# A change to a kernel

A Trainium2 kernel in raw Bass. Each change is traced through the code before it is run; then its result is given, and at the end why.

## The inputs

The reference program's inputs, by name, type and shape:

~~~text
x: float32 [1250, 768]
src: int32 [41250]
dst: int32 [41250]
L0_gnn_Wsrc: float32 [2, 768, 768]
L0_gnn_bsrc: float32 [2, 768]
L0_gnn_Wdst: float32 [2, 768, 768]
L0_gnn_bdst: float32 [2, 768]
L0_gnn_attn: float32 [2, 8, 96]
L0_gnn_ln_w: float32 [2, 768]
L0_gnn_ln_b: float32 [2, 768]
L0_gnn_on_w: float32 [768]
L0_gnn_on_b: float32 [768]
L0_mix_W_qkv: float32 [768, 2304]
L0_mix_b_qkv: float32 [2304]
L0_mix_W_out: float32 [768, 768]
L0_mix_b_out: float32 [768]
L0_ffn_in_weight: float32 [384, 768]
L0_ffn_in_bias: float32 [384]
L0_ffn_out_weight: float32 [384, 768]
~~~

## The kernel

This version passes the check below. Parts that the changes do not touch are left out, as marked.

~~~python
from contextlib import ExitStack, contextmanager
import concourse.bass as bass
from concourse import mybir
F32, BF16, I32 = mybir.dt.float32, mybir.dt.bfloat16, mybir.dt.int32
ALU, ACT, AX = mybir.AluOpType, mybir.ActivationFunctionType, mybir.AxisListType
P = 128
N, D, E = 1250, 768, 41250
LAYERS, H = 2, 8
HD = D // H
NT = -(-N // P)
FULL = N // P
LAST = N - FULL * P
KC = D // P
HALF = D // 2
HK = P // H
HW = HD + 1
QUAD = 4
# ... lines 18 to 21 left out
G = 4
ME = G * P
TILE_BITS = 7
UNROLL = 4
S = 32
QS = P // S
QS_BITS = 2
NS = NT * QS
TILES = (E + NS * (P - 1)) // P
NM = -(-TILES // G)
# ... lines 32 to 37 left out
BANK = 512
# ... lines 39 to 50 left out
class Link:
    def __init__(self, engine, sem, at=0):
        self.engine, self.sem, self.at = engine, sem, at
    def __call__(self, instruction):
        self.at = self.at + 1
        instruction.then_inc(self.sem, 1)
        self.engine.wait_ge(self.sem, self.at)
def allocator(nc, ctx):
    def sb(name, shape, dtype=F32):
        return ctx.enter_context(nc.sbuf_tensor(name, shape, dtype))
# ... lines 61 to 116 left out
        for _ in range(ROOT_STEPS):
# ... lines 118 to 135 left out
def sort_edges(src, dst, nc, iota_p, src_pad, dst_pad, unsorted, src_raw, dst_raw, **_):
    C = RAW // ME
    with nc.If(nc.values_load(unsorted[0:1, 0:1], min_val=0, max_val=E) > 0):
        with ExitStack() as ctx:
# ... lines 140 to 143 left out
            row_i, row, junk = sb("so_row_i", [P, ME], I32), sb("so_row", [P, ME]), sb("so_junk", [P, ME])
# ... lines 145 to 149 left out
            ps = ctx.enter_context(nc.psum_tensor("so_ps", [P, G], F32))
# ... lines 151 to 240 left out
        at = j * NM
# ... lines 242 to 247 left out
EARLY = NT - LATE
def persistent(nc, sb):
    def dram(name, shape, dtype=F32):
        return nc.dram_tensor(name, shape, dtype).ap()
    return dict(
# ... lines 253 to 265 left out
        block_of=sb("block_of", [1, NM * G], I32),
# ... lines 267 to 282 left out
def by_head(ap):
    return ap.rearrange("p (g h r) -> p h g r", h=H, r=QUAD)
BANKS = 4
# ... lines 286 to 288 left out
TAIL = 3
JOINED, ALONE = ((0, 1), (2, 3)), (4, 5)
LOOPS = (NM - TAIL) // UNROLL
# ... lines 292 to 294 left out
def places_of(nc, engine, places, m, macros, count=NS):
    return nc.values_load_multi_w_load_instructions(places[0:1, bass.ds(m * G, macros * G)], engines=(engine,), min_val=0, max_val=count - 1,
                                                    skip_runtime_bounds_check_because="a count of the blocks before the last one, or a spare one")[1]
def macro(i, k):
    return i * UNROLL + k, k % UNROLL, i + k // UNROLL
AT_SIGNALS = ("cleared", "index_ready", "index_seen", "place_ready", "turned_done", "bent", "heads_done", "scanned", "raised", "dropped",
              "turned_back", "weights_ready", "lined_ready", "spread_ready", "totalled", "added", "firsts", "merge_ready", "merged",
              "merge_seen", "joined", "linear_ready")
def attend_signals(nc):
    return [nc.alloc_semaphore("at_" + s) for s in (*AT_SIGNALS, *(f"{s}{b}" for s in ("local_loaded", "flags_loaded", "gathered") for b in range(UNROLL)))]
class Ahead:
    def __init__(self, nc, sb):
        self.room = sb("ah_room", [P, 2 * G * TX])
        self.w_src, self.w_loaded = self.room[:, 0:KC * D].rearrange("p (c n) -> p c n", c=KC), nc.alloc_semaphore("ah_w_loaded")
# ... lines 309 to 311 left out
        self.attn_rows, self.attn_size, self.attn_sign = sb("ah_attn_rows", [KC, P]), sb("ah_attn_size", [P, KC]), sb("ah_attn_sign", [P, KC])
        self.cont_b, self.ends = sb("ah_cont_b", [P, 1], BF16), sb("ah_ends", [P, 2])
        self.pair_sign, self.sign_mask = sb("ah_pair_sign", [P, KC]), sb("ah_sign_mask", [P, KC, H])
def attend(layer, ahead, sums, table, local_rows, run_flags, src_index, dst_local, first_dst, still_first, block_of, sum_of,
           iota_row, split_of, ident, head_rows, quarter_mask, dst_rows, sems, nc, **_):
    with ExitStack() as ctx:
        def sb(name, shape, dtype=F32):
            return ctx.enter_context(nc.sbuf_tensor(f"{name}_{layer}", shape, dtype))
        def psum(name):
            return ctx.enter_context(nc.psum_tensor(f"{name}_{layer}", [P, BANK], F32))
# ... lines 322 to 338 left out
        turned = [psum(f"at_turned{c}") for c in range(BANKS)]
        heads = psum("at_heads")
# ... lines 341 to 352 left out
        with nc.Block() as block:
# ... lines 354 to 375 left out
            def _(pool):
                def gather(m, b, paced=True):
                    pool.wait_ge(index_ready, m + 1)
                    for j in range(G):
# ... lines 380 to 384 left out
                        pool.indirect_dma_start(rows[b][:, j, :], None, table,
                                                bass.IndirectOffsetOnAxis(index[b][:, j:j + 1], 0)).then_inc(gathered[b], 16)
# ... lines 387 to 393 left out
                for b in range(UNROLL):
                    pool.wait_ge(gathered[b], landed(layer, b, len(range(b, NM, UNROLL))))
            @block.scalar
            def _(act):
                def bend(m, b, c, first=False):
# ... lines 399 to 401 left out
                    act.activation(relu[c][:], turned[chunk(b, c)][:], ACT.Relu, scale=attn_size[:, c:c + 1]).then_inc(bent, 1)
# ... lines 403 to 411 left out
                def factors(m, b):
                    act.wait_ge(turned_back, 2 * m + 2)
                    for j in range(G):
                        act.activation(factor[b % 2][:, j, :], back[:, P + j * HH:P + (j + 1) * HH], ACT.Exp,
                                       scale=first_dst[:, bass.ds(m * G + j, 1)]).then_inc(weights_ready, 1)
                def slot(turn, head, first=False, fresh=False):
                    if turn:
                        bend(turn[0], turn[1], 0, first)
                        bend(turn[0], turn[1], 1, first)
                    if head:
                        weights(head[0])
                        drops(head[0], head[1])
                    if turn:
                        bend(turn[0], turn[1], 2, first)
                        bend(turn[0], turn[1], 3, first)
                        bend(turn[0], turn[1], 4, first)
                    if head:
                        factors(head[0], head[1])
                    if turn:
                        bend(turn[0], turn[1], 5, first)
# ... lines 432 to 444 left out
            def _(pe):
# ... lines 446 to 489 left out
                def messages(m, b, pair):
                    if pair == 0:
                        spread_there = count(m + 1)
                        pe.wait_ge(spread_ready, spread_there)
                    for j in (2 * pair, 2 * pair + 1):
                        for h in range(H):
                            last = pe.matmul(part(j)[h % HM * S:(h % HM + 1) * S, h // HM, :], spread[:, j, h, :],
                                             rows[b][:, j, :].rearrange("p (g h r) -> p h g r", h=H, r=QUAD)[:, h], start=True, stop=True)
# ... lines 498 to 508 stand in the diff
                        turn_chunk(*turn, at, 0)
                        turn_chunk(*turn, at, 1)
# ... lines 511 to 534 stand in the diff
            @block.vector
            def _(dve):
                def build_place(m, b, round):
                    dve.wait_ge(local_loaded[b], 16 * (round + 1))
                    dve.tensor_scalar(place[b][:], place[b][:], split_of[0:SP_ROWS], None, ALU.is_equal).then_inc(place_ready, 1)
                def line_up(m, fresh):
# ... lines 541 to 548 left out
                def scan_left(m, b, round):
# ... lines 550 to 552 left out
                    dve.tensor_tensor_scan(left[b % 2][:], flags[b][:, 0, :], heads[:, 0:P], left[(b + 1) % 2][:, P - 1:P],
# ... lines 554 to 557 left out
                def shift(m):
                    dve.wait_ge(scanned, m * SCANS + (SCANS + 2))
                    dve.tensor_tensor(shifted[:], heads[:, 0:P], right[:], ALU.subtract).then_inc(scanned, 1)
                def first_maximum(m):
                    dve.scalar_tensor_tensor(first_max[:], right[:, 0:1], still_first[:, bass.ds(m, 1)], first_max[:], ALU.add, ALU.max).then_inc(scanned, 1)
                def spread_out(m, b):
                    dve.wait_ge(lined_ready, m + 1)
                    dve.wait_ge(weights_ready, m * EXPS + (EXPS + 1))
                    dve.tensor_tensor(spread[:], lined[:].unsqueeze(2).broadcast_to([P, G, H, S]),
                                      weight[:].rearrange("p (j h) -> p j h", j=G).unsqueeze(3).broadcast_to([P, G, H, S]), ALU.mult).then_inc(spread_ready, 1)
# ... lines 568 to 576 left out
                def line_linear(m, b, round, fresh):
                    dve.wait_ge(gathered[b], landed(layer, b, round + 1))
                    if not fresh:
                        dve.wait_ge(turned_done, m * KC)
                    dve.tensor_copy(linear[:, :, 0:H], rows[b][:, :, D + 1::QUAD]).then_inc(linear_ready, 1)
                def copy_index(m, b):
                    dve.tensor_copy(index[b][:], rows_of(src_index, m)).then_inc(index_ready, 1)
                def slot(head, message, turn=None, after=None, fresh=False, more=False):
                    if message:
                        at = places_of(nc, mybir.EngineType.DVE, sum_of, message[0], 1, NS + G - 1)
                    if head:
                        line_up(head[0], fresh)
                        join(head[0])
                    if message:
                        for j in range(G // 2):
                            add_total(message[0], message[1], j, at)
                    if more:
                        dve.wait_ge(totalled, message[0] * 2 + 2)
                        copy_index(message[0] + UNROLL, message[1])
                    if head:
                        scan_left(*head)
                        scan_right(head[0], head[1])
                        shift(head[0])
                        first_maximum(head[0])
                    if message:
                        for j in range(G // 2, G):
                            add_total(message[0], message[1], j, at)
                    if after:
                        build_place(*after)
                    if turn:
                        line_linear(*turn, head is None)
                    if head:
                        spread_out(head[0], head[1])
# ... lines 610 to 711 left out
def load_and_mix(keep, lists, first_ps, turn_bias, query_products, query_exp, take_query, bias_turned, x, src, dst, W_qkv, b_qkv, nodes_t, kv, wq, q_bias, wq_loaded, q_bias_loaded, nc, nodes, ident, iota_p, node_of, split_of, iota_row,
                 row_valid, head_mask, head_rows, quarter_mask, src_pad, dst_pad, unsorted, **_):
    with ExitStack() as ctx:
# ... lines 715 to 722 left out
        here, after, falls = sb("mx_here", [EP, ER]), sb("mx_after", [EP, ER]), sb("mx_falls", [EP, ER])
# ... lines 724 to 726 left out
        turned = first_ps[:].rearrange("p b n -> p (b n)")
# ... lines 728 to 738 left out
        w_loaded = [keep([f"mx_w_loaded{s}{half}" for half in range(2)]) for s in range(2)]
# ... lines 740 to 966 left out
ROWS = 4
def mix_queries_out_and_index(keep, lists, first_ps, room, query, query_products, query_exp, take_query, q_done, q_ready, ahead, Wsrc, W_qkv, kv, wq, wq_loaded, out_loads, x, dst, w_out, out_bias, offset, out_loaded, mixed_t, x_mix, late_mixed, nc, ident, iota_p, node_of, split_of, iota_row, src_index,
                      dst_local, first_dst, still_first, block_of, sum_of, src_pad, dst_pad, local_rows, global_rows, run_flags, block_list, **_):
    with ExitStack() as ctx:
# ... lines 971 to 974 left out
        before = sb("ix_before", [1, 1])
# ... lines 976 to 985 left out
        row, same, near, diff = (sb("ix_" + s, [1, NM, G]) for s in ("row", "same", "near", "diff"))
        spare = sb("ix_spare", [1, G])
        runs = sb("ix_runs", [P, COLS, 2, P], BF16)
        banks = ctx.enter_context(nc.psum_tensor("mx_banks", [P, 6, BANK], F32))
        num_ps, den_ps = ([banks[:, 2 * k + b, :] for b in range(2)] for k in range(2))
        out_ps, ps = [banks[:, 4:6, :], first_ps[:]], banks[:, 0:3, :]
# ... lines 992 to 1000 left out
        gathered = nc.alloc_semaphore("ix_gathered")
        with nc.Block() as block:
# ... lines 1003 to 1118 left out
            def _(dve):
# ... lines 1120 to 1127 left out
                def add_tile(t):
                    dve.wait_ge(x_loaded[t % ROWS], 16 * (t // ROWS + 1))
                    row = total[t % ROWS]
                    step(dve.tensor_tensor(row, row, out_bias[:], ALU.add))
                    dve.wait_ge(done, t + 1)
                    halves = row.rearrange("p (s d) -> p s d", s=2)
# ... lines 1134 to 1223 left out
def mix(keep, ahead, sums, Wsrc, x, src, dst, W_qkv, b_qkv, W_out, b_out, on_b, k):
    nc = k["nc"]
    with ExitStack() as ctx:
# ... lines 1227 to 1230 left out
        first_ps = ctx.enter_context(nc.psum_tensor("mx_first_ps", [P, 2, BANK], F32))
# ... lines 1232 to 1271 left out
class RowNorms:
    def __init__(self, nc, sb, name, parts, kinds):
        self.exponent, self.order, self.rooted = sb(name + "_exponent", [P, kinds * max(n for _, n in parts)]), nc.alloc_semaphore(name + "_order"), nc.alloc_semaphore(name + "_rooted")
# ... lines 1275 to 1296 left out
    def ready(self, engine, t, kind=0):
        engine.wait_ge(self.rooted, self.part_of(t) * self.kinds + kind + 1)
    def scales(self, step, part, kind=0):
# ... lines 1300 to 1305 left out
class Settle:
    def __init__(self, nc, sb, psum, name, layer, sums, nodes, ident, ln_w, ln_b, norms, spare_ps=None, spared=0):
        self.spare_ps, self.spared = spare_ps, spared
        self.norms, self.parts = norms, norms.parts
        self.layer, self.sums, self.nodes, self.ident, self.ln_w, self.ln_b = layer, sums, nodes, ident, ln_w, ln_b
# ... lines 1311 to 1315 left out
        self.moved_ps = psum
        (self.loaded, self.moved, self.order, self.averaged, self.below, self.exp_done, self.lifted, self.settled, self.centred, self.squared,
         self.shrunk, self.finished) = (nc.alloc_semaphore(f"{name}_{s}") for s in (
# ... lines 1319 to 1321 left out
    def load(self, sp):
        sp.dma_start(self.gain[:], self.ln_w[self.layer:self.layer + 1, :].broadcast_to([P, D])).then_inc(self.loaded, 16)
        sp.dma_start(self.offset[:], self.ln_b[self.layer:self.layer + 1, :].broadcast_to([P, D])).then_inc(self.loaded, 16)
# ... lines 1325 to 1333 left out
    def heads(self, ap):
# ... lines 1335 to 1381 left out
assert sum(n for _, n in TURN_PARTS) == NT
PAIR_TILES, ALONE_TILES = tuple((t, t + 1) for t in range(0, NT - 2, 2)), (NT - 2, NT - 1)
SOURCE_ORDER = (*ALONE_TILES, *(t for one, two in PAIR_TILES for t in (two, one)))
DEST_ORDER = (*(t for one, two in PAIR_TILES for t in (two, one)), *ALONE_TILES)
PIECES, STEPS = 7, 8
HALF_C = KC // 2
class Halves:
    def __init__(self, nc, sb, name, dst_rows, node_t, banks):
        slots = dst_rows[:].rearrange("p s d -> p (s d)").bitcast(F32).rearrange("p (q t x) -> p q t x", q=QS, t=NT)
        self.node_t, self.banks = node_t, banks
        chunks = [slots[:, q, t, :] for t in range(NT - 4) for q in range(2)]
        spare = [slots[:, q, t, :] for t in range(NT - 4, NT - 2) for q in range(2)] + [slots[:, q, t, :] for t in ALONE_TILES for q in range(QS)]
        self.w_sums = [[side[n * HALF_C:(n + 1) * HALF_C] for n in range(4)] for side in (chunks, spare)]
        self.node_sums = [[slots[:, q, t, :].rearrange("p (c n) -> p c n", c=HALF_C) for t, q in ((two, 2), (two, 3), (one, 2), (one, 3))]
# ... lines 1396 to 1414 stand in the diff
        s1, s2, s3, s4 = self.node_sums[pair]
        step(dve.tensor_tensor(s1, two[:, 0], two[:, 1], ALU.add))
        step(dve.tensor_tensor(s2, s1, one[:, 0], ALU.subtract))
        step(dve.tensor_tensor(s3, one[:, 0], two[:, 0], ALU.subtract))
        step(dve.tensor_tensor(s4, one[:, 1], s2, ALU.subtract))
        dve.sem_inc(self.nodes_summed, 1)
    def multiply(self, pe, side, pair, w):
        k = side * len(PAIR_TILES) + pair
        a, b, d, e = self.banks[k % 2]
        one, two = (self.node_t[t] for t in PAIR_TILES[pair])
        s1, s2, s3, s4 = ([each[:, c] for c in range(HALF_C)] for each in self.node_sums[pair])
        t1, t2, t3, t4 = self.w_sums[side]
        x11, x12, x21, x22 = ([x[:, half, c] for c in range(HALF_C)] for x in (one, two) for half in range(2))
        w11, w21 = ([w[:, half * HALF_C + c, 0:HALF] for c in range(HALF_C)] for half in range(2))
        w22 = [w[:, HALF_C + c, HALF:] for c in range(HALF_C)]
        def piece(into, left, right):
            for c in range(HALF_C):
                last = pe.matmul(into, left[c], right[c], start=c == 0, stop=c == HALF_C - 1)
            last.then_inc(self.piece_done, 1)
        if k > 1:
            pe.wait_ge(self.piece_taken, STEPS * (k - 1))
        piece(a, x11, w11)
        pe.wait_ge(self.w_summed, side + 1)
        pe.wait_ge(self.nodes_summed, pair + 1)
        piece(b, s2, t2)
        piece(d, s1, t1)
        pe.wait_ge(self.piece_taken, STEPS * k + 1)
        piece(a, x12, w21)
        pe.wait_ge(self.piece_taken, STEPS * k + 2)
        piece(b, s3, t3)
        piece(e, x22, t4)
        pe.wait_ge(self.piece_taken, STEPS * k + 5)
        piece(d, s4, w22)
    def opening(self, step, side, pair, offset):
        dve, k = step.engine, side * len(PAIR_TILES) + pair
        a, b, d, e = self.banks[k % 2]
        dve.wait_ge(self.piece_done, PIECES * k + 1)
        step(dve.tensor_tensor(self.first[:], a, offset[:, HALF:], ALU.add))
        dve.sem_inc(self.piece_taken, 1)
        dve.wait_ge(self.piece_done, PIECES * k + 2)
        step(dve.tensor_tensor(self.second[:], b, self.first[:], ALU.add))
        dve.sem_inc(self.piece_taken, 1)
    def middle(self, step, side, pair, row_one, row_two):
# ... lines 1458 to 1460 left out
        dve.wait_ge(self.piece_done, PIECES * k + 4)
        step(dve.tensor_tensor(half_of(row_one, 0), by_rows(a), by_rows(self.first[:]), ALU.add))
        dve.sem_inc(self.piece_taken, 1)
        dve.wait_ge(self.piece_done, PIECES * k + 5)
        step(dve.tensor_tensor(self.third[:], b, self.second[:], ALU.add))
        dve.sem_inc(self.piece_taken, 1)
        step(dve.tensor_tensor(half_of(row_two, 1), by_rows(d), by_rows(self.third[:]), ALU.add))
        step(dve.tensor_tensor(self.second[:], d, self.second[:], ALU.add))
        dve.sem_inc(self.piece_taken, 1)
        step(dve.tensor_tensor(self.third[:], self.third[:], self.apart[:], ALU.add))
        dve.sem_inc(self.piece_taken, 1)
    def closing_two(self, step, side, pair, row_two):
        dve, k = step.engine, side * len(PAIR_TILES) + pair
        dve.wait_ge(self.piece_done, PIECES * k + 6)
        step(dve.tensor_tensor(half_of(row_two, 0), by_rows(self.banks[k % 2][3]), by_rows(self.third[:]), ALU.add))
        dve.sem_inc(self.piece_taken, 1)
    def closing_one(self, step, side, pair, row_one):
        dve, k = step.engine, side * len(PAIR_TILES) + pair
        dve.wait_ge(self.piece_done, PIECES * k + 7)
        step(dve.tensor_tensor(half_of(row_one, 1), by_rows(self.banks[k % 2][2]), by_rows(self.second[:]), ALU.add))
        dve.sem_inc(self.piece_taken, 1)
# ... lines 1482 to 1487 left out
def heads_half(ap, half):
    return ap.rearrange("p (g x) -> p g x", x=H * QUAD)[:, :, half * H * QUAD // 2:(half + 1) * H * QUAD // 2]
def turnover(layer, ahead, Wsrc, bsrc, Wdst, bdst, attn, ln_w, ln_b, sums, dst_rows, worn, index_ready, place_ready, local_loaded, gathered, nc, ident, split_of, local_rows, nodes, table, head_mask,
             src_index, run_flags, global_rows, **_):
    with ExitStack() as ctx:
        sb = allocator(nc, ctx)
        name = f"pr{layer}"
        room = sums[:].rearrange("p s d -> p (s d)")[:, 0:KC * D]
        w_src, bias = ahead.w_src, [sb(f"{name}_b{s}", [P, D]) for s in range(2)]
        if layer:
            w_dst = room.rearrange("p (c n) -> p c n", c=KC)
            slots = dst_rows[:].rearrange("p s d -> p (s d)").bitcast(F32).rearrange("p (q t c n) -> p q t c n", q=QS, t=NT, n=P)
            node_t = [slots[:, 0:2, t] for t in range(NT)]
        else:
            w_dst = sb(name + "_w_dst", [P, KC, D])[:]
            node_t = [turned_nodes(sums)[:, :, t * P:(t + 1) * P].rearrange("p (q c) n -> p q c n", q=2) for t in range(NT)]
        attn_lin, prod = sb(name + "_attn_lin", [P, D]), sb(name + "_prod", [P, D])
        src_row = [ahead.room[:, KC * D + b * TX:KC * D + (b + 1) * TX] for b in range(2)]
        parts = [sb(f"{name}_parts{b}", [P, SPLIT, D], BF16) for b in range(2)]
        turned = ctx.enter_context(nc.psum_tensor(name + "_turned", [P, 2 * BANK], F32))
        ps = [ctx.enter_context(nc.psum_tensor(f"{name}_ps{b}", [P, 2, BANK], F32)) for b in range(2)]
        moved_ps = ctx.enter_context(nc.psum_tensor(name + "_moved_ps", [P, 2, BANK], F32))
        (dst_w_loaded, attn_loaded, attn_ready, bias_loaded, turned_done, node_t_ready, product_done, product_taken, row_ready, order,
         split_ready, split_done, ones_made) = (nc.alloc_semaphore(f"{name}_{s}") for s in (
             "dst_w_loaded", "attn_loaded", "attn_ready", "bias_loaded", "turned_done", "node_t_ready", "product_done",
             "product_taken", "row_ready", "order", "split_ready", "split_done", "ones_made"))
        row_stored, parts_moved = ([nc.alloc_semaphore(f"{name}_{s}{b}") for b in range(2)] for s in ("row_stored", "parts_moved"))
# ... lines 1515 to 1525 stand in the diff
        held = KC * D if layer else NT * D
# ... lines 1527 to 1538 stand in the diff
                    settle.norms.scales(step, turn)
                if settle:
# ... lines 1541 to 1549 stand in the diff
                    for k, at in enumerate((first, last)):
                        pool.dma_start(ahead.ends[quarter, k:k + 1], global_rows[at:at + 1].rearrange("(o e) -> o e", o=1).broadcast_to([S, 1])).then_inc(ends_loaded, 16)
                if settle:
                    for turn in range(2, TURNS - 1):
                        scale(turn)
# ... lines 1555 to 1559 left out
                if halves:
                    pool.wait_ge(halves.piece_done, PIECES * len(PAIR_TILES))
                else:
                    pool.wait_ge(product_done, 2 * NT)
                pool.wait_ge(index_ready, UNROLL)
                for b in range(2):
                    for j in range(G):
                        pool.sem_inc(rest_cleared, 1)
                        pool.indirect_dma_start(ahead.rows[b][:, j, :], None, table,
                                                bass.IndirectOffsetOnAxis(ahead.index[b][:, j:j + 1], 0)).then_inc(gathered[b], 16)
# ... lines 1570 to 1572 left out
                else:
                    for pair, tiles in enumerate(PAIR_TILES):
                        pool.wait_ge(halves.piece_done, PIECES * (len(PAIR_TILES) + pair + 1))
                        for t in tiles:
                            pool.memset(turned_nodes(sums)[:, :, t * P:(t + 1) * P], 0.0).then_inc(sums_cleared, 1)
                    for n, t in enumerate(ALONE_TILES):
                        pool.wait_ge(product_done, 2 * (len(ALONE_TILES) + n + 1))
                        pool.memset(turned_nodes(sums)[:, :, t * P:(t + 1) * P], 0.0).then_inc(sums_cleared, 1)
            @block.sync
            def _(sp):
                def load_w(into, w, loaded):
                    sp.dma_start(into, w[layer].rearrange("(c p) n -> p c n", p=P)).then_inc(loaded, 16)
# ... lines 1585 to 1592 left out
                sp.dma_start(prod[:], attn.rearrange("l h d -> l (h d)")[layer:layer + 1, :].broadcast_to([P, D])).then_inc(attn_loaded, 16)
                for s, b in enumerate((bsrc, bdst)):
                    sp.dma_start(bias[s][:], b[layer:layer + 1, :].broadcast_to([P, D])).then_inc(bias_loaded, 16)
# ... lines 1596 to 1607 left out
                for b in range(2):
                    sp.dma_start(ahead.place[b][:], local_rows[b:b + 1].rearrange("o j e -> o (j e)").broadcast_to([SP_ROWS, ME])).then_inc(local_loaded[b], 16)
# ... lines 1610 to 1618 left out
            def _(act):
                def copy_turned(i):
                    act.wait_ge(turned_done, i + 1)
                    act.activation(buffer(i), turned[:, 0:D].rearrange("p (q c n) -> p q c n", q=2, n=P), ACT.Copy).then_inc(node_t_ready, 1)
# ... lines 1623 to 1629 left out
                def scale_attn():
                    act.wait_ge(attn_loaded, 16)
                    act.activation(by_head(attn_lin[:]), prod[:].rearrange("p (h g r) -> p h g r", h=H, r=QUAD), ACT.Copy, scale=SLOPE).then_inc(attn_ready, 1)
                if settle:
# ... lines 1634 to 1636 left out
                    for turn in range(TURNS):
# ... lines 1638 to 1642 left out
                            settle.bend(act, t)
                        for t in first[1:2]:
                            copy_turned(t)
                        for t in second:
                            settle.square(act, t)
# ... lines 1648 to 1653 stand in the diff
                act.wait_ge(split_done, 2 * SPLIT * NT)
                for q in range(QS // 2, QS):
                    act.dma_start(dst_rows[0:SP_ROWS, dests[-1] + q * NT, :], parts[(NT - 1) % 2][q * S:(q + 1) * S, :, :]).then_inc(parts_moved[(NT - 1) % 2], 16)
            @block.tensor
            def _(pe):
                def turn_tile(t):
# ... lines 1660 to 1662 left out
                    for c in range(KC):
                        last = pe.transpose(turned[:, c * P:(c + 1) * P], nodes[:, t, c * P:(c + 1) * P], ident[:])
                    last.then_inc(turned_done, 1)
                def product(i, w, between=None):
                    if settle and i < NT:
                        pe.wait_ge(node_t_ready, i + 1)
                    if i > 1:
                        pe.wait_ge(product_taken, i - 1)
                    if settle and i == 1:
                        pe.wait_ge(settle.averaged, settle.spared)
                    for half in range(2):
                        if half and between:
                            between()
                        for c in range(KC):
                            last = pe.matmul(ps[i % 2][:, half, 0:HALF], buffer(i)[:, c // HALF_C, c % HALF_C], w[:, c, half * HALF:(half + 1) * HALF],
                                             start=c == 0, stop=c == KC - 1)
                        last.then_inc(product_done, 1)
                def turn_attn():
                    pe.wait_ge(attn_rows_loaded, 16 * KC)
                    pe.transpose(turned_attn, ahead.attn_rows[:], ident[0:KC, 0:KC]).then_inc(attn_turned, 1)
                def lone_product(n, w):
                    tile = node_t[ALONE_TILES[n % 2]]
                    for half in range(2):
                        for c in range(KC):
                            last = pe.matmul(ps[n % 2][:, half, 0:HALF], tile[:, c // HALF_C, c % HALF_C], w[:, c, half * HALF:(half + 1) * HALF],
                                             start=c == 0, stop=c == KC - 1)
                        last.then_inc(product_done, 1)
                def first_pass(turn):
                    coming = turned_in(turn)
                    turn_tile(coming[0])
                    if turn == 0:
                        settle.move(pe, MOVED_FIRST)
                        pe.wait_ge(ahead.w_loaded, 16 * (layer + 1))
                    for n, t in enumerate(coming):
                        def between():
                            if n == 0:
                                for u in coming[1:2]:
# ... lines 1700 to 1702 left out
                        product(t, w_src, between)
                if settle:
                    for t in range(MOVED_FIRST):
                        settle.move(pe, t)
                    for turn in range(TURNS):
                        first_pass(turn)
                else:
                    pe.wait_ge(ahead.w_loaded, 16 * (layer + 1))
# ... lines 1711 to 1718 stand in the diff
                pe.wait_ge(dst_w_loaded, 16)
                if settle:
                    turn_attn()
                    for t in range(NT):
                        product(NT + t, w_dst)
                else:
                    for pair in range(len(PAIR_TILES)):
                        halves.multiply(pe, 1, pair, w_dst)
                    pe.wait_ge(halves.piece_taken, STEPS * (2 * len(PAIR_TILES) - 1))
                    lone_product(2, w_dst)
                    lone_product(3, w_dst)
            @block.vector
            def _(dve):
                step, settling = Link(dve, order), Link(dve, settle.order) if settle else None
                def add_bias(i, row, offset, ready=()):
                    for half in range(2):
                        heads = slice(half * H // 2, (half + 1) * H // 2)
                        dve.wait_ge(product_done, 2 * i + half + 1)
                        step(dve.tensor_tensor(by_head(row[:, 0:D])[:, heads], ps[i % 2][:, half, 0:HALF].rearrange("p (h g r) -> p h g r", h=H // 2, r=QUAD),
                                               offset[:, half * HALF:(half + 1) * HALF].rearrange("p (h g r) -> p h g r", h=H // 2, r=QUAD), ALU.add))
                        for signal in ready:
                            dve.sem_inc(signal, 1)
                    dve.sem_inc(product_taken, 1)
                def stored(n):
                    if n > 1:
                        dve.wait_ge(row_stored[n % 2], 16 * (n // 2))
                def linear_part(n):
                    row = src_row[n % 2]
                    step(dve.tensor_tensor(prod[:], row[:, 0:D], attn_lin[:], ALU.mult))
                    step(dve.tensor_reduce(row[:, D + 1::QUAD], by_head(prod[:]), AX.XY, ALU.add))
# ... lines 1749 to 1753 left out
                def split_up(n):
                    for s in range(SPLIT - 1):
                        for half in range(2):
                            dve.wait_ge(split_done, 2 * (SPLIT * n + s) + half + 1)
                            rest = heads_half(dst_row_of[n % 2][:], half)
                            step(dve.tensor_tensor(rest, rest, heads_half(parts[n % 2][:, s, :], half), ALU.subtract))
# ... lines 1760 to 1764 left out
                def spare_sums(offset):
                    step(dve.tensor_tensor(halves.apart[:], offset[:, 0:HALF], offset[:, HALF:], ALU.subtract))
                def source_pair(pair):
                    at = len(ALONE_TILES) + 2 * pair
# ... lines 1769 to 1810 left out
                if settle:
# ... lines 1812 to 1818 left out
                    for turn in range(TURNS + 1):
                        behind, closing, coming, later = (turned_in(turn + k) for k in (-1, 0, 1, 2))
# ... lines 1821 to 1823 left out
                        for t in coming[1:2]:
# ... lines 1825 to 1828 left out
                        for t in behind[0:1]:
                            source(t)
                        for t in coming:
                            settle.add(dve, t)
                        for t in behind[1:2]:
                            source(t)
# ... lines 1835 to 1842 stand in the diff
                    spare_sums(bias[0])
                    source(0)
# ... lines 1845 to 1855 stand in the diff
                    dve.wait_ge(fresh, 1)
                    for b in range(UNROLL):
                        dve.tensor_copy(ahead.index[b][:], rows_of(src_index, b)).then_inc(index_ready, 1)
                def first_places():
                    for b in range(2):
                        dve.wait_ge(local_loaded[b], 16)
                        dve.tensor_scalar(ahead.place[b][:], ahead.place[b][:], split_of[0:SP_ROWS], None, ALU.is_equal).then_inc(place_ready, 1)
# ... lines 1863 to 1883 left out
def finish(on_w, in_weight, in_bias, out_weight, W_out, out, ln_w, ln_b, sums, nc, ident, nodes, x_mix, late_mixed, **_):
    with ExitStack() as ctx:
# ... lines 1886 to 1897 left out
        turned = ctx.enter_context(nc.psum_tensor("fi_turned", [P, 2 * BANK], F32))
        hidden_ps = [ctx.enter_context(nc.psum_tensor(f"fi_hidden_ps{b}", [P, BANK], F32)) for b in range(2)]
        out_ps = ctx.enter_context(nc.psum_tensor("fi_out_ps", [P, 2, BANK], F32))
        moved_ps = ctx.enter_context(nc.psum_tensor("fi_moved_ps", [P, 2, BANK], F32))
# ... lines 1902 to 1911 left out
        settle = Settle(nc, sb, moved_ps, "se", LAYERS - 1, sums, nodes, ident, ln_w, ln_b, norms, out_ps, AHEAD)
# ... lines 1913 to 1916 left out
        with nc.Block() as block:
# ... lines 1918 to 1956 left out
            def _(act):
# ... lines 1958 to 1997 left out
                for part in range(len(LAST_PARTS) + 1):
                    done, now, coming = (tiles(part + k) for k in (-1, 0, 1))
# ... lines 2000 to 2096 left out
            def _(dve):
# ... lines 2098 to 2112 left out
                def add(t):
                    dve.wait_ge(node_ready, t + 1)
                    for half in range(2):
                        row = y[:, t, half * HALF:(half + 1) * HALF]
# ... lines 2117 to 2125 left out
                def add_late():
                    dve.wait_ge(y_loaded[LAST_OF], 16)
                    for half in range(2):
                        row = y[:, EARLY, half * HALF:(half + 1) * HALF]
# ... lines 2130 to 2140 left out
                for part in range(len(LAST_PARTS)):
                    before, done, now, coming = (tiles(part + k) for k in (-2, -1, 0, 1))
# ... lines 2143 to 2166 left out
def program(nc, x, src, dst, Wsrc, bsrc, Wdst, bdst, attn, ln_w, ln_b, on_w, on_b, W_qkv, b_qkv, W_out, b_out,
            in_weight, in_bias, out_weight, out):
    with ExitStack() as ctx:
# ... lines 2170 to 2172 left out
        with ExitStack() as inner, ExitStack() as held:
            ahead, worn = Ahead(nc, allocator(nc, inner)), []
# ... lines 2175 to 2203 left out
~~~

## The check

Each version is built for the chip and then run in the instruction-level simulator with its race detector on. The run must end, and the outputs must be finite and agree with the reference within bounds. A version can fail by a data race, a semaphore race, a deadlock, NaN or inf, wrong values, a read of memory that it has not written, or a refusal by the build. The simulator fills memory that was never written with NaN and refuses most reads of bytes that still belong to an earlier tile.

## Change 1, to the kernel above

~~~diff
--- before.py
+++ after.py
@@ -498,11 +498,15 @@
                     last.then_inc(totalled, 1)
                 def blocks(m):
                     return places_of(nc, mybir.EngineType.PE, block_of, m, 1)
-                def slot(turn, head, message):
+                carried = [pe.alloc_register(f"at_block{j}_{layer}") for j in range(G)]
+                def carry_blocks(m):
+                    pe.reg_load(carried, block_of[0:1, bass.ds(m * G, G)])
+                def carried_blocks():
+                    return [pe.snap(reg, min_val=0, max_val=NS - 1) for reg in carried]
+                def slot(turn, head, message, at, coming=None):
                     if message:
                         for pair in range(2):
                             messages(message[0], message[1], pair)
-                    at = blocks(turn[0]) if turn else None
                     if head:
                         sum_heads(head[0], head[1])
                     if turn:
@@ -511,24 +515,31 @@
                         turn_chunk(*turn, at, 2)
                     if head:
                         turn_back(head[0])
+                    following = None
                     if turn:
                         turn_chunk(*turn, at, 3)
+                        if coming:
+                            following = coming(turn[0] + 1)
                         turn_chunk(*turn, at, 4)
                     if head:
                         sum_drops(head[0])
                     if turn:
                         turn_linear(turn[0])
                         turn_chunk(*turn, at, 5)
+                    return following
                 pe.sem_inc(weights_ready, EXPS)
                 pe.sem_inc(added, ADDS)
-                slot(macro(0, 0), None, None)
-                slot(macro(0, 1), macro(0, 0), None)
+                at = slot(macro(0, 0), None, None, blocks(0), blocks)
+                slot(macro(0, 1), macro(0, 0), None, at, carry_blocks)
                 with pe.Fori(0, LOOPS) as i:
+                    at = carried_blocks()
                     for k in range(UNROLL):
-                        slot(macro(i, k + 2), macro(i, k + 1), macro(i, k))
-                slot(macro(LOOPS, 2), macro(LOOPS, 1), macro(LOOPS, 0))
-                slot(None, macro(LOOPS, 2), macro(LOOPS, 1))
-                slot(None, None, macro(LOOPS, 2))
+                        at = slot(macro(i, k + 2), macro(i, k + 1), macro(i, k), at, blocks if k < UNROLL - 1 else carry_blocks)
+                slot(macro(LOOPS, 2), macro(LOOPS, 1), macro(LOOPS, 0), carried_blocks())
+                slot(None, macro(LOOPS, 2), macro(LOOPS, 1), None)
+                slot(None, None, macro(LOOPS, 2), None)
+                for reg in carried:
+                    pe.free_register(reg)
                 pe.wait_ge(merge_ready, 1)
                 pe.wait_ge(weights_ready, NM * EXPS + EXPS)
                 pe.matmul(back[:, 0:2 * G * HH], head_rows[:], gap[:].rearrange("p s k -> p (s k)"), start=True, stop=True).then_inc(merged, 1)
@@ -1396,19 +1407,19 @@
                           for one, two in PAIR_TILES]
         self.first, self.second, self.third = (sb(f"{name}_part{k}", [P, HALF]) for k in range(3))
         self.apart = sb(name + "_apart", [P, HALF])
-        self.w_summed, self.nodes_summed, self.piece_done, self.piece_taken = (
-            nc.alloc_semaphore(f"{name}_{signal}") for signal in ("w_summed", "nodes_summed", "piece_done", "piece_taken"))
+        self.w_summed, self.w_order, self.nodes_summed, self.piece_done, self.piece_taken = (
+            nc.alloc_semaphore(f"{name}_{signal}") for signal in ("w_summed", "w_order", "nodes_summed", "piece_done", "piece_taken"))
     def sum_weights(self, step, side, w):
-        dve = step.engine
+        pool = step.engine
         t1, t2, t3, t4 = self.w_sums[side]
         for c in range(HALF_C):
             w11, w12 = w[:, c, 0:HALF], w[:, c, HALF:]
             w21, w22 = w[:, HALF_C + c, 0:HALF], w[:, HALF_C + c, HALF:]
-            step(dve.tensor_tensor(t1[c], w12, w11, ALU.subtract))
-            step(dve.tensor_tensor(t2[c], w22, t1[c], ALU.subtract))
-            step(dve.tensor_tensor(t3[c], w22, w12, ALU.subtract))
-            step(dve.tensor_tensor(t4[c], w21, t2[c], ALU.subtract))
-        dve.sem_inc(self.w_summed, 1)
+            step(pool.tensor_tensor(t1[c], w12, w11, ALU.subtract))
+            step(pool.tensor_tensor(t2[c], w22, t1[c], ALU.subtract))
+            step(pool.tensor_tensor(t3[c], w22, w12, ALU.subtract))
+            step(pool.tensor_tensor(t4[c], w21, t2[c], ALU.subtract))
+        pool.sem_inc(self.w_summed, 1)
     def sum_nodes(self, step, pair):
         dve = step.engine
         one, two = (self.node_t[t] for t in PAIR_TILES[pair])
@@ -1515,11 +1526,11 @@
         settle = Settle(nc, sb, moved_ps, f"se{layer}", layer - 1, sums, nodes, ident, ln_w, ln_b, RowNorms(nc, sb, name + "_norms", TURN_PARTS, 1), ps[1], 3) if layer else None
         dst_row = settle.junk if layer else sb(name + "_dst_row", [P, D])
         halves = None if layer else Halves(nc, sb, name, dst_rows, node_t, (
-            [ps[b][:, half, 0:HALF] for b in range(2) for half in range(2)],
-            [*(moved_ps[:, half, 0:HALF] for half in range(2)), *(turned[:, half * BANK:half * BANK + HALF] for half in range(2))]))
+            [*(moved_ps[:, half, 0:HALF] for half in range(2)), *(turned[:, half * BANK:half * BANK + HALF] for half in range(2))],
+            [ps[b][:, half, 0:HALF] for b in range(2) for half in range(2)]))
         sources, dests = (SOURCE_ORDER, DEST_ORDER) if halves else (range(NT), range(NT))
         dst_row_of = [dst_row, prod] if halves else [dst_row, dst_row]
-        turned_attn, attn_taken = moved_ps[:, 0, BANK - KC:], nc.alloc_semaphore(name + "_attn_taken")
+        turned_attn, attn_taken = ps[0][:, 0, BANK - KC:], nc.alloc_semaphore(name + "_attn_taken")
         attn_rows_loaded, attn_turned, ends_loaded, fresh, rest_cleared, sums_cleared = (nc.alloc_semaphore(f"{name}_{s}") for s in (
             "attn_rows_loaded", "attn_turned", "ends_loaded", "fresh", "rest_cleared", "sums_cleared"))
         MOVES = QS * 16
@@ -1527,12 +1538,23 @@
         flat = sums[:].rearrange("p s d -> p (s d)")
         def buffer(i):
             return node_t[i % NT]
+        def load_attn_rows(engine):
+            for c in range(KC):
+                engine.dma_start(ahead.attn_rows[c:c + 1, :], attn.rearrange("l h d -> (l h d)")[layer * D:(layer + 1) * D]
+                                 .rearrange("(h c g r) -> c g h r", c=KC, g=HK // QUAD, r=QUAD)[c:c + 1]).then_inc(attn_rows_loaded, 16)
         with nc.Block() as block:
             @block.gpsimd
             def _(pool):
+                if halves:
+                    sums_step = Link(pool, halves.w_order)
+                    pool.wait_ge(ahead.w_loaded, 16)
+                    halves.sum_weights(sums_step, 0, w_src)
                 for signal in worn:
                     pool.sem_clear(signal)
                 pool.sem_inc(fresh, 1)
+                if halves:
+                    pool.wait_ge(dst_w_loaded, 16)
+                    halves.sum_weights(sums_step, 1, w_dst)
                 step = Link(pool, settle.norms.order) if settle else None
                 def scale(turn):
                     pool.wait_ge(settle.squared, sum(TURN_PARTS[turn]))
@@ -1541,9 +1563,8 @@
                     step(pool.memset(settle.norms.exponent[:], -0.5))
                     scale(0)
                     scale(1)
-                for c in range(KC):
-                    pool.dma_start(ahead.attn_rows[c:c + 1, :], attn.rearrange("l h d -> (l h d)")[layer * D:(layer + 1) * D]
-                                 .rearrange("(h c g r) -> c g h r", c=KC, g=HK // QUAD, r=QUAD)[c:c + 1]).then_inc(attn_rows_loaded, 16)
+                if settle:
+                    load_attn_rows(pool)
                 for j in range(G):
                     quarter, first, last = slice(j * S, (j + 1) * S), 1 + j * NM * P, (j + 1) * NM * P
                     pool.dma_start(ahead.cont_b[quarter], run_flags[0:1, j, 0:1].broadcast_to([S, 1])).then_inc(ends_loaded, 16)
@@ -1648,6 +1669,7 @@
                         for t in third[0:1]:
                             settle.bend(act, t)
                 else:
+                    load_attn_rows(act)
                     scale_attn()
                 for t in range(NT):
                     split(t)
@@ -1711,8 +1733,8 @@
                     lone_product(0, w_src)
                     turn_attn()
                     lone_product(1, w_src)
+                    halves.multiply(pe, 0, 0, w_src)
                     pe.wait_ge(product_taken, len(ALONE_TILES))
-                    halves.multiply(pe, 0, 0, w_src)
                     pe.wait_ge(attn_taken, 1)
                     for pair in range(1, len(PAIR_TILES)):
                         halves.multiply(pe, 0, pair, w_src)
@@ -1835,8 +1857,6 @@
                         for t in later[0:1]:
                             take(t)
                 else:
-                    dve.wait_ge(ahead.w_loaded, 16)
-                    halves.sum_weights(step, 0, w_src)
                     halves.sum_nodes(step, 0)
                     dve.wait_ge(bias_loaded, 32)
                     dve.wait_ge(attn_ready, 1)
@@ -1845,11 +1865,8 @@
                     turn_attn()
                     dve.sem_inc(attn_taken, 1)
                     source(1)
-                    dve.wait_ge(dst_w_loaded, 16)
                     for pair in range(len(PAIR_TILES)):
                         source_pair(pair)
-                        if pair == 0:
-                            halves.sum_weights(step, 1, w_dst)
                     spare_sums(bias[1])
                     halves.opening(step, 1, 0, bias[1])
                 def copy_index():
~~~

### Trace

1. The diff, hunk by hunk.
 - `attend`, PE: four registers `carried`, loaded by `carry_blocks` from `block_of`. `slot` takes `at` and `coming`, and the block numbers for the next turn load between chunks 3 and 4.
 - `Halves`: new semaphore `w_order`; `sum_weights` issues on `pool`. It touches `w_sums` (in `dst_rows`), `w_src` and `w_dst`.
 - `turnover` set-up: the two `Halves` bank sets swap (even k now `moved_ps`/`turned`, odd k now `ps`). `turned_attn` moves from `moved_ps` to `ps[0][:, 0, BANK - KC:]`.
 - Pool block: weight sums of both sides at the start, around the clearing of `worn`. `load_attn_rows` is on Pool with `settle`, on ACT otherwise.
 - PE: `halves.multiply(pe, 0, 0, w_src)` moves before the `product_taken` wait.
 - DVE: the weight sums and their two load waits go.

2. Carried block numbers. NT = 10 and NS = 40. TILES = (41250 + 5080) // 128 = 361, so NM = 91 and LOOPS = 22. Prologue: `blocks(0)` serves turn 0; its `coming` loads 1; the second slot calls `carry_blocks(2)`. In the loop at i = 0, k = 0 the turn is 2 from `carried_blocks()`. k = 0, 1, 2 load 3, 4, 5, and k = 3 (turn 5) carries 6. At i = 1, k = 0 the turn is 6. At i = 21, k = 3 the turn is 89 and carries 90; the slot after the loop is `macro(22, 2)`, turn 90. No index reaches 91.

 Can a carried register be overwritten while its value is in use? The carried value is used only in the k = 0 slot (and after the loop), while `carry_blocks` runs only in the k = 3 slot, whose own `at` came from `blocks`. Each read goes through `pe.snap`. The counts close.

3. Weight sums on Pool. The operands are fp32 in SBUF, none in PSUM, and a subtract is ordinary Pool elementwise work. t2 reads t1 and t4 reads t2; each is followed by `self.engine.wait_ge(self.sem, self.at)` from `Link`, so every result has landed before the next instruction. `pool.sem_inc(self.w_summed, 1)` follows the last wait. PE waits for `w_summed` at 1 for side 0 and 2 for side 1; the increments come in that order from one engine.

 Are the reads loaded? `pool.wait_ge(ahead.w_loaded, 16)` and `pool.wait_ge(dst_w_loaded, 16)` stand in front. Do the destinations overlap? Side 0 uses tiles 0 to 5, q 0 and 1 (12 chunks). Side 1 uses tiles 6 and 7, q 0 and 1, and tiles 8 and 9, q 0 to 3 (12 chunks). `node_sums` uses q 2 and 3 of tiles 0 to 7. All are disjoint, so side 1 may be written early.

4. Does the Pool wait form a cycle? `fresh` is raised after the side 0 sums and before the `dst_w_loaded` wait, so a waiter on `fresh` needs only `w_loaded`. The SP line issuing the `w_dst` load is left out. `attn_rows` no longer sits behind Pool when `halves` exists: ACT issues the six DMAs before `scale_attn()`, giving 96, which PE's `turn_attn` awaits. No cycle is visible.

5. The early multiply, k = 0. Its banks are now `moved_ps` and `turned`, which the lone products do not use. DVE reaches `opening` for pair 0 after `source(1)`, which needs only lone product 1, already issued. k = 1 uses `ps`, after `product_taken` 2 and `attn_taken` 1. k = 2 waits for `piece_taken` 8. The opening of side 0 closes as far as the lone products go.

6. `turned_attn` in `ps[0]`, bank 0. Lone product 0 writes columns 0 to 383 of that bank, and `turn_attn()` then transposes into columns 506 to 511. Bytes are disjoint, but is the bank? DVE's `source(0)` reaches `add_bias`, whose half 0 reads `ps[0][:, 0, 0:HALF]` after `product_done` 1. PE's transpose waits only for `attn_rows_loaded`; `product_taken` is awaited later. So nothing printed orders the DVE read before the PE write in one bank and the same quadrants. The Trainium skill's PSUM page says two engines on one bank and quadrant at once collide even at disjoint columns.

 In layer 1 the same happens: `product` for i = 9 awaits `product_taken` 8, so the bank of product 8 may still be read when `turn_attn()` writes it, with only `dst_w_loaded` and `attn_rows_loaded` between. The line that issues that load is left out, so layer 1 stays open. Layer 0 does not close.

7. The swapped sets at the far end. There are four pairs, so k runs 0 to 7, and k = 7 is side 1, pair 3. Before, odd k used `moved_ps`/`turned`; now k = 7 uses `ps`: a = `ps[0]` half 0, b = `ps[0]` half 1, d = `ps[1]` half 0, e = `ps[1]` half 1. After the multiplies PE runs:
 `pe.wait_ge(halves.piece_taken, STEPS * (2 * len(PAIR_TILES) - 1))`, then `lone_product(2, w_dst)` and `lone_product(3, w_dst)`. The value is 8 * 7 = 56: everything through k = 6 taken, nothing of k = 7. In the version before, k = 6 owned `ps`, so 56 was exactly the needed count.

8. Does k = 7's own last wait cover the gap? DVE's eight increments for k = 7 are: 57 a (opening), 58 b, 59 a (row_one), 60 b (third), 61 d (second), 62 an SBUF-only sum, 63 e (`closing_two`), 64 d (`closing_one`). `multiply` waits for `STEPS * k + 5` = 61 before its final `piece(d, s4, w22)`. So a and b are both read for the last time before that point, and `lone_product(2)` into `ps[0]` is safe.

 `lone_product(3)` writes `ps[n % 2]` = `ps[1]`: half 0 is d and half 1 is e. The final d piece has just been produced, and its only reader, `closing_one`, waits for `piece_done` 56 and increments to 64. The reader of e increments to 63. `lone_product` holds no wait of any kind, printed in full: it starts with `pe.matmul(..., start=c == 0, ...)`. PE is past 61 and never asks for 63 or 64. So PE overwrites columns 0 to 383 of d and e with no semaphore edge from the DVE reads of those bytes.

 Does time spent in lone product 2 help? It delays the write, so the reads may well finish first and the numbers be right, but time is not an order. DVE's later `add_bias` waits on `product_done`, which gates DVE on PE, the wrong direction.

9. Remaining places. The Pool gathers into `ahead.rows` still wait for `piece_done` 28, after every side 0 product; Pool's own reads of `w_src` finished under `Link`. The clearing of `sums` waits on `piece_done` for side 1 and `product_done` for the lone tiles, both unchanged. `turned_attn` is read before `attn_taken`, which PE awaits before k = 1 in layer 0, so that read is ordered.

10. Weighing. The carried registers and Pool sums close. In layer 0 two orders are missing, both over PSUM: the transpose into the bank `source(0)` reads (same bank, different columns), met first; and `lone_product(3)` over the last d and e pieces of k = 7 (same bytes), missing on every schedule. The second alone suffices for a race detector even if the values come out right. The forecast is a data race in PSUM between PE writes and DVE reads.

Verdict before the run: it fails with a data race (chance of passing: 4 in 100).

### Result

The version failed with a data race.

~~~text
PsumBankConflict: PSUM bank conflict (core 0): PE WRITE(pr0_ps0) and the earlier DVE READ(pr0_ps0) both use PSUM bank 2, partitions 0-31, and nothing orders them: the earlier instruction is DVE instruction #394 and engine PE is only synchronized with DVE instructions through #386.
Prior Instruction I-3335 : DVE TensorTensor wait:S[pr0_product_done]>=1 out=[dt.float32@ah_room_set+4608:[[6400, 128], [4, 4], [32, 24], [1, 4]]] in=[dt.float32@pr0_ps0_set:[[1024, 128], [1, 384]], dt.float32@pr0_b0_set:[[768, 128], [1, 384]]] op=AluOpType.add  update:S[pr0_order]++1
Current Instruction I-3061 :  PE Matmult wait:S[pr0_attn_rows_loaded]>=96 out=[dt.float32@pr0_ps0_set+506:[[1024, 128], [1, 6]]] in=[dt.float32@ident_set:[[128, 6], [1, 6]], dt.float32@ah_attn_rows_set:[[128, 6], [1, 128]]] start_tensor_calc=True stop_tensor_calc=True is_transpose=True tile_size=(32, 128) tile_position=(0, 0)  update:S[pr0_attn_turned]++1
~~~

## Trying a fix

Step 6 found it: PE I-3061 writes `turned_attn` at `pr0_ps0` column 506 while DVE #394, half 0 of `source(0)`, may read that bank; PE covers DVE only through #386. Its layer 1 case and step 8's missing order before `lone_product(3)` are mended too.

~~~diff
--- before.py
+++ after.py
@@ -1531,5 +1531,5 @@
         sources, dests = (SOURCE_ORDER, DEST_ORDER) if halves else (range(NT), range(NT))
         dst_row_of = [dst_row, prod] if halves else [dst_row, dst_row]
-        turned_attn, attn_taken = ps[0][:, 0, BANK - KC:], nc.alloc_semaphore(name + "_attn_taken")
+        turned_attn, attn_taken = (ps[0] if halves else moved_ps)[:, 0, BANK - KC:], nc.alloc_semaphore(name + "_attn_taken")
         attn_rows_loaded, attn_turned, ends_loaded, fresh, rest_cleared, sums_cleared = (nc.alloc_semaphore(f"{name}_{s}") for s in (
             "attn_rows_loaded", "attn_turned", "ends_loaded", "fresh", "rest_cleared", "sums_cleared"))
@@ -1732,6 +1732,7 @@
                     pe.wait_ge(ahead.w_loaded, 16 * (layer + 1))
                     lone_product(0, w_src)
+                    lone_product(1, w_src)
+                    pe.wait_ge(product_taken, 1)
                     turn_attn()
-                    lone_product(1, w_src)
                     halves.multiply(pe, 0, 0, w_src)
                     pe.wait_ge(product_taken, len(ALONE_TILES))
@@ -1747,6 +1748,6 @@
                     for pair in range(len(PAIR_TILES)):
                         halves.multiply(pe, 1, pair, w_dst)
-                    pe.wait_ge(halves.piece_taken, STEPS * (2 * len(PAIR_TILES) - 1))
                     lone_product(2, w_dst)
+                    pe.wait_ge(halves.piece_taken, STEPS * 2 * len(PAIR_TILES))
                     lone_product(3, w_dst)
             @block.vector
~~~

`product_taken` 1 follows both reads of `ps[0]`, and DVE raises it before its own `turn_attn()`, so no cycle arises. Count 64 covers the last reads of d and e; 61 already covers a and b for `lone_product(2)`. Layer 1 returns to the bank of the passing version. The main risks are the left-out DVE order around the last `closing_one`, which could deadlock, and a hidden fault in the Pool sums or the carried registers. Chance of passing: 83 in 100.

The patched version passed the check.

The run confirms that the three mended places together pass; it tests neither the hunk for layer 1 nor that before `lone_product(3, w_dst)` alone, and the patched version was not run on a chip. The patch cures the fault. It gives up some overlap: the transpose and the early multiply behind it now follow DVE's reads of lone product 0. The early multiply still precedes the wait for `product_taken` 2.

## Why change 1 failed

The deciding rule, stated by the message and by the Trainium skill's PSUM page, is that PE and DVE need an order per bank and quadrant, disjoint columns included. Before the change the transpose went to `moved_ps`, which the lone products do not use, and `attn_taken` preceded k = 1, the first multiply on it.

By that page, an overlap in time on a chip raises `PSUM_COLLISION` and mostly spoils the reader's data, so a run on a chip can meet this fault too; the failing version was not run on one.

The trace in hindsight. The forecast was right, and step 6 decided it.

Step 2 is false in "`carry_blocks` runs only in the k = 3 slot": the prologue's second slot also calls it, as that step says earlier. Nothing follows from it.

The second fault, steps 7 and 8, recounts correctly (56, 61, 63, 64), but the failing run stopped earlier, so no run showed it alone. The patched version asks for 64 before `lone_product(3, w_dst)`. Step 6 left layer 1 open on a left-out line; the patched version puts that transpose back in `moved_ps`, so the result does not settle whether it raced.

To carry over. When a small PSUM result is moved into another tensor's unused columns, check which engine may still be reading any part of that bank in the same quadrants, and find the wait between that read and the new write. When bank sets are swapped, recount the waits sized for the old last owner.
